# A change to a kernel

A Trainium2 kernel in raw Bass. Each change is traced through the code before it is run; then its result is given, and at the end why.

## The inputs

The reference program's inputs, by name, type and shape:

~~~text
x: float32 [4, 512, 512]
ctx_1024: float32 [4, 512, 256]
L0_attn_w_q: float32 [512, 512]
L0_attn_w_k: float32 [512, 512]
L0_attn_w_v: float32 [512, 512]
L0_attn_w_o: float32 [512, 512]
L0_xattn_in_proj_w: float32 [512, 256]
L0_xattn_conv_w: float32 [512, 4]
L0_xattn_conv_b: float32 [512]
L0_xattn_x_proj_w: float32 [48, 512]
L0_xattn_dt_proj_w: float32 [512, 16]
L0_xattn_dt_proj_b: float32 [512]
L0_xattn_A_log: float32 [512, 16]
L0_xattn_D: float32 [512]
L0_ffn_router_w: float32 [8, 512]
L0_ffn_w_gate: float32 [8, 352, 512]
L0_ffn_w_up: float32 [8, 352, 512]
L0_ffn_w_down: float32 [8, 512, 352]
~~~

## The kernel

This version passes the check below. Parts that the changes do not touch are left out, as marked.

~~~python
from contextlib import ExitStack
import concourse.bass as bass
from concourse import mybir
P = 128
NB, S, E = 4, 512, 512
KT = E // P
TOK = NB * S
TT = TOK // P
TB = S // P
HD, HG = 32, 4
NG = 4
NST = 16
# ... lines 13 to 15 left out
DR = 16
NBC = 2 * NST
XR = 3 * NBC + DR
TURNS = NB * NG
NE, FI = 8, 352
FK = 3
# ... lines 22 to 26 left out
KB = 1024
# ... lines 28 to 37 left out
F16 = mybir.dt.float16
MAX_STEP = [[m for m in range(16) if 1 + m // 3 == n] for n in range(NST)]
# ... lines 40 to 51 stand in the diff
    def turn(self, i, per):
        self.at, self.n, self.per = i * per + self.done, 0, per
    def ended(self, turns):
        assert self.n == self.per, (self.n, self.per)
        self.done, self.n, self.per = self.done + turns * self.per, 0, None
        self.at = self.done
    def mark(self, ins):
        ins.then_inc(self.sem, 1)
        self.n += 1
        if self.per is None:
            self.done, self.at, self.n = self.done + 1, self.done + 1, 0
        return self.at + self.n
    def link(self, ins):
        self.eng.wait_ge(self.sem, self.mark(ins))
def apart(eng, steps):
    eng.sem_inc(steps, 1)
def decoder_layer(nc, x, ctx_t, w_attn_t, in_w_t, ssm_par, xp_t, dt_w_t, router_t, wg_t, wu_t, wd_t,
                  k_square, k_sel, k_shift, k_head, k_route, out):
    x_tok = x.rearrange("b (t p) c -> b p t c", p=P)
    with ExitStack() as ctx:
        base = (nc.sbuf_base + 63) // 64 * 64
        def at(name, offset, shape, dt):
            return nc.alloc_sbuf_tensor_at(name, shape, dt, offset=base + int(offset))
        def psum(name, shape, dt):
            return ctx.enter_context(nc.psum_tensor(name, shape, dt))
        def sem(name):
            return ctx.enter_context(nc.semaphore(name))
        o = 0
        def take(name, shape, dt, size):
            nonlocal o
            t = at(name, o, shape, dt)
            o += size
# ... lines 84 to 92 stand in the diff
        q16 = take("q16", [P, S], BF16, KB)
        k16 = take("k16", [P, S], BF16, KB)
        vf = take("vf", [P, TB, HG, HD + 1], F32, 2112)
        pT = take("pT", [P, NPT, S], F32, NPT * 2 * KB)
        sp_ab = take("sp_ab", [P, S], F32, 2 * KB)
        sp_ex = take("sp_ex", [P, S], F32, 2 * KB)
        sp_u1 = take("sp_u1", [P, S], F32, 2 * KB)
# ... lines 100 to 105 stand in the diff
        f_junk = at("f_junk", 0, [P, KT, E], F32)
        f_xc = at("f_xc", 8 * KB, [P, TB, E], F32)
        f_xm = at("f_xm", 16 * KB, [P, TB, E], F32)
        f_xq = at("f_xq", 24 * KB, [P, TB, E], BF16)
        f_dg = at("f_dg", 28 * KB, [P, TB, P], F32)
# ... lines 111 to 125 stand in the diff
        j_x = at("j_x", 128 * KB, [P, TB, E], F32)
        wT = at("wT", 136 * KB, [P, 4, KT, E], BF16)
        j_q = at("j_q", 136 * KB, [P, TB, E], BF16)
        j_qT = at("j_qT", 140 * KB, [P, KT, S], BF16)
        j_m = at("j_m", 144 * KB, [P, 2, E], F32)
# ... lines 131 to 136 left out
        maskK = take("maskK", [P, P], BF16, 256)
        triB = take("triB", [P, P], BF16, 256)
# ... lines 139 to 145 stand in the diff
        wstat = take("wstat", [P, 3, 4], F32, 64)
        cqk = take("cqk", [P, 2], F32, 64)
# ... lines 148 to 168 left out
        assert o <= 198 * KB + 256, o / KB
        xd = at("xd", 199 * KB, [XR, TOK], F32)
# ... lines 171 to 177 stand in the diff
        wd = at("wd", 88 * KB, [P, NE, FK, E], F32)
        e_x = at("e_x", 136 * KB, [P, 2, E], F32)
# ... lines 180 to 212 left out
        assert o <= 146 * KB, o / KB
        iota_e = c_route[:, 0:TT * NE].rearrange("p (t e) -> p t e", e=NE)
# ... lines 215 to 224 stand in the diff
        d_x = [sem(f"d_x{i}") for i in range(NB)]
        d_zero, d_route = sem("d_zero"), sem("d_route")
        consts, zeroed = sem("consts"), sem("zeroed")
        wabs_done, wsum_done, wt_done = sem("wabs_done"), sem("wsum_done"), sem("wt_done")
        dve_steps, act_steps, pool_steps = sem("dve_steps"), sem("act_steps"), sem("pool_steps")
# ... lines 230 to 247 stand in the diff
        d_jx, j_used, j_quant, j_tr, j_trev, j_proj, j_x1, j_stats, j_rstd, j_silu, j_zt, j_gate = map(
            sem, ("d_jx", "j_used", "j_quant", "j_tr", "j_trev", "j_proj", "j_x1", "j_stats", "j_rstd",
                  "j_silu", "j_zt", "j_gate"))
        j_stats2, j_rstd2, j_nm2, j_norm, j_nt, j_ntev, j_lg, j_lgev = map(
            sem, ("j_stats2", "j_rstd2", "j_nm2", "j_norm", "j_nt", "j_ntev", "j_lg", "j_lgev"))
# ... lines 253 to 257 left out
        d_ey = [sem("d_ey0"), sem("d_ey1")]
        hi_done, w_split, e_hi = sem("hi_done"), sem("w_split"), sem("e_hi")
        e_tr, e_trev, e_g, e_silu, e_act, e_at, e_atev, e_d, e_dev = map(
            sem, ("e_tr", "e_trev", "e_g", "e_silu", "e_act", "e_at", "e_atev", "e_d", "e_dev"))
        vf_ones = sem("vf_ones")
# ... lines 263 to 268 stand in the diff
            def load_w(w):
                sp.dma_start(w_stage[:, w], w_attn_t[w].rearrange("(k p) o -> p k o", p=P)).then_inc(d_w[w], 16)
            def load_x(b):
                sp.dma_start(xa[:, b * TB:(b + 1) * TB], x_tok[b]).then_inc(d_x[b], 16)
            def load_ctx(b):
                sp.dma_start(f_ctx[:, b], ctx_t[b].rearrange("(k p) l -> p k l", p=P)).then_inc(d_ctx[b > 0], 16)
# ... lines 275 to 281 stand in the diff
            sp.dma_start(in_w[:], in_w_t.rearrange("(k p) o -> p k o", p=P)).then_inc(d_ssm, 16)
            load_ctx(0)
            sp.dma_start(dt_w[:], dt_w_t).then_inc(d_ssm, 16)
            sp.dma_start(xp_w[:], xp_t.rearrange("(g p) c -> p g c", p=P)).then_inc(d_ssm, 16)
            sp.dma_start(rw[:], router_t.rearrange("(k p) e -> p k e", p=P)).then_inc(d_const, 16)
            for w in range(1, 4):
                load_w(w)
            for b in range(1, NB):
                load_x(b)
                load_ctx(b)
# ... lines 292 to 297 stand in the diff
                    sp.dma_start(wd[:, e, 0:FK - 1], wd_t[e, 0:(FK - 1) * P].rearrange("(f p) o -> p f o", p=P)).then_inc(d_wd, 16)
                    sp.dma_start(wd[0:FL, e, FK - 1], wd_t[e, (FK - 1) * P:FI]).then_inc(d_wd, 16)
            for b in range(NB):
                sp.wait_ge(j_used, b + 1)
                sp.dma_start(j_x[:], x_tok[b]).then_inc(d_jx, 16)
# ... lines 303 to 323 left out
            for c in range(4):
                sp.wait_ge(d_out[c], 16 * (TT // 4))
        @block.gpsimd
        def _(pool):
            own = Chain(pool, pool_own)
            nc.gpsimd.memset(zeros[:], 0.0).then_inc(zeroed, 1)
# ... lines 330 to 351 stand in the diff
                    own.link(nc.gpsimd.tensor_tensor(sp_ab[:], sp_u1[:], sp_one[:, 0:1].broadcast_to([P, S]), ALU.subtract))
                elif part == 1:
                    own.link(nc.gpsimd.tensor_tensor(sp_ex[:], sp_ex[:], sp_ab[:], ALU.subtract))
                elif part == 2:
                    pool.wait_ge(dt_relu, i)
                    own.link(nc.gpsimd.tensor_tensor(sp_ab[:], sp_ex[:], du[:, par_], ALU.add))
                elif part == 3:
                    pool.wait_ge(dt_ln, i)
                    own.link(nc.gpsimd.tensor_tensor(delta[:, par_], delta[:, par_], sp_ab[:], ALU.add))
                    pool.sem_inc(dt_done, 1)
                else:
                    nc.gpsimd.tensor_tensor(du[:, par_], delta[:, par_], uy[:, nx], ALU.mult).then_inc(du_done, 1)
            pool.wait_ge(dt_u1, 1)
# ... lines 365 to 383 stand in the diff
                pool.wait_ge(j_stats, b + 1)
                nc.gpsimd.tensor_tensor(rstd[:], vare[:], halfs[:], ALU.pow).then_inc(j_rstd, 1)
            def rstd_2(b):
                pool.wait_ge(j_stats2, b + 1)
                nc.gpsimd.tensor_tensor(rs2[:, bass.ts(b, TB)], vare[:], halfs[:], ALU.pow).then_inc(j_rstd2, 1)
# ... lines 389 to 403 left out
            for t in range(TT):
                if t >= 4:
                    pool.wait_ge(o_done, t - 3)
                for j in range(2):
                    pool.indirect_dma_start(
                        out=o_r[:, t % 4, j], out_offset=None, in_=slots_y,
                        in_offset=bass.IndirectOffsetOnAxis(ap=slot[:, j, t:t + 1], axis=0)).then_inc(g_row[t % 4], 16)
# ... lines 411 to 417 stand in the diff
            def magnitudes(w):
                act.wait_ge(d_w[w], 16)
                own.link(nc.scalar.activation(f_junk[:], w_stage[:, w], ACT.Abs, accum_out=wstat[:, 0, w:w + 1]))
                act.sem_inc(wabs_done, 1)
            magnitudes(0)
            def take_in(b, g):
                act.wait_ge(f_in, b * NG + g + 1)
                nc.scalar.activation(f_xp[:, g, DC - 1:], bank[3 + g % 2][:], ACT.Copy).then_inc(f_inev, 1)
            def first_tap(b, g):
                act.wait_ge(f_inev, b * NG + g + 3)
# ... lines 428 to 447 stand in the diff
            def take_xd(b):
                act.wait_ge(f_xd, b + 1)
                nc.scalar.activation(xd[:, bass.ts(b, S)], bank[5][0:XR, :], ACT.Copy).then_inc(f_xdev, 1)
            def front(b, before):
# ... lines 452 to 461 left out
                if before is None:
# ... lines 463 to 477 stand in the diff
                                         bank[t % 2].bitcast(BF16)[:, 0:E].rearrange("p (k c) -> p k c", k=KT),
# ... lines 479 to 486 stand in the diff
                silu_u(b, 3)
            front(0, None)
            with act.Fori(0, NB - 1) as i:
# ... lines 490 to 505 left out
            act.wait_ge(f_silu, NB * NG + 2)
            nc.scalar.preload_act_table_set("natural_log_exp_and_others")
            own.link(nc.scalar.activation(negA[:], par[:, :, DC + 3:], ACT.Exp))
            own.link(nc.scalar.activation(negA[:], negA[:], ACT.Copy, scale=-1.0))
            for part in range(4):
# ... lines 511 to 537 stand in the diff
                        apart(act, act_steps)
                        nc.scalar.activation(q16[:], qf[:], ACT.Copy).then_inc(q16_done, 1)
                        act.wait_ge(k_ev, it + 1)
                        apart(act, act_steps)
                        nc.scalar.activation(k16[:], kf[:], ACT.Copy).then_inc(k16_done, 1)
                        act.wait_ge(v_ps, it + 1)
                        for t in range(TB):
                            ins = nc.scalar.activation(vf[:, t, :, 0:HD],
                                                       ps_v[:, t * P:(t + 1) * P].rearrange("p (h d) -> p h d", d=HD),
                                                       ACT.Identity, scale=dqv[:, bass.ds(b * TB + t, 1)])
                        ins.then_inc(v_ev, 1)
                    if n == 1:
                        nc.scalar.activation(dt_wc[:], dt_w[:, bass.ds((it + 1) % NG * P, P)], ACT.Copy).then_inc(dtw_ev, 1)
                    for hh in QZ_STEP.get(n, []):
                        nc.scalar.activation(qz[hh % 2][:], qf[:], ACT.Copy, scale=headm[:, hh:hh + 1]).then_inc(qz_done, 1)
# ... lines 553 to 558 stand in the diff
                        hh, kt = i // TB, i % TB
                        w = S - kt * P
# ... lines 561 to 567 stand in the diff
            act.sem_inc(main_done, 1)
# ... lines 569 to 573 left out
            def gate(b, t):
                nc.scalar.activation(j_z[:, t], xa[:, b * TB + t], ACT.Silu, bias=nmean[:, t:t + 1],
                                     scale=rstd[:, t:t + 1]).then_inc(j_silu, 1)
            def norm(b):
# ... lines 578 to 581 left out
                for t in range(TB):
                    act.wait_ge(j_nt, b * TB + t + 1)
                    nc.scalar.activation(j_n[:, t % 2], xa[:, b * TB + t], ACT.Identity,
                                         bias=nm2[:, bass.ds(b * TB + t, 1)],
                                         scale=rs2[:, bass.ds(b * TB + t, 1)]).then_inc(j_norm, 1)
# ... lines 587 to 656 left out
        def _(pe):
# ... lines 658 to 666 left out
            def project_in(b, g):
                pe.wait_ge(f_inev, b * NG + g + 1)
                for k in range(KC):
                    last = mm(bank[3 + g % 2][:], in_w[:, k, g * P:(g + 1) * P], f_ctx[:, b, k],
                              start=k == 0, stop=k == KC - 1)
                last.then_inc(f_in, 1)
            def project_xd(b):
                pe.wait_ge(f_silu, b * NG + NG + 2)
                pe.wait_ge(f_xdev, b + 1)
                for g in range(NG):
                    last = mm(bank[5][0:XR, :], xp_w[:, g], uy[:, b * NG + g], start=g == 0, stop=g == NG - 1)
                last.then_inc(f_xd, 1)
            def front(b, before):
# ... lines 680 to 685 left out
                for t in range(TB):
                    pe.wait_ge(f_quant, b * TB + t + 1)
                    pe.wait_ge(f_trev, b * TB + t + 1)
                    for k in range(KT):
                        last = nc.tensor.transpose(bank[t % 2].bitcast(BF16)[:, k * P:(k + 1) * P],
# ... lines 691 to 697 left out
            mm(bank[7][:, 0:3], onesF[:], wstat[:, 0, 1:], start=True, stop=True).then_inc(wsum_done, 1)
            pe.wait_ge(d_ctx[1], 16 * (NB - 1))
            with pe.Fori(0, NB - 1) as i:
                front(i + 1, i)
            pe.wait_ge(f_trev, TT + 2)
# ... lines 703 to 720 stand in the diff
                        last = mm(ps_y[:, t * P:(t + 1) * P], hC[:, n % NHC, t * P:(t + 1) * P], identF[:],
                                  start=n == 0 and t == 0, stop=n == NST - 1, is_transpose=True, skip_group_check=True)
                    last.then_inc(y_acc, 1)
# ... lines 724 to 755 left out
                def values(i):
                    hh, kt = i // TB, i % TB
                    pe.wait_ge(exp_done, it * 16 + i + 2)
                    if kt == 0 and hh >= 2:
                        pe.wait_ge(o_ev, it * HG + hh + 1)
                    for qt in range(kt, TB):
                        last = mm(ps_o[hh % 2][:, qt * (HD + 1):(qt + 1) * (HD + 1)], pT[:, i % NPT, (qt - kt) * P:(qt - kt + 1) * P],
# ... lines 763 to 775 stand in the diff
                            mm(ps_y[:, t * P:(t + 1) * P], Du[:, t * P:(t + 1) * P], identF[:], start=False, stop=False,
                               is_transpose=True, skip_group_check=True)
                    if n == 0:
# ... lines 779 to 781 left out
                        for k in range(KT):
                            last = mm(ps_misc[:], wT[:, 0, k, bass.ds(g * P, P)], xqT[:, k, bass.ds(b * S, S)],
# ... lines 784 to 786 left out
                        for k in range(KT):
                            last = mm(ps_k[:], wT[:, 1, k, bass.ds(g * P, P)], xqT[:, k, bass.ds(b * S, S)],
                                      start=k == 0, stop=k == KT - 1)
                        last.then_inc(k_ps, 1)
                        for t in range(TB):
                            for k in range(KT):
                                last = mm(ps_v[:, t * P:(t + 1) * P], xqT[:, k, bass.ds(b * S + t * P, P)],
# ... lines 794 to 797 left out
                    if n == MT_STEP:
                        pe.wait_ge(mhl_done, it + 1)
                        pe.wait_ge(dt_abs, it + 2)
                        for t in range(TB):
                            last = nc.tensor.transpose(ps_misc.bitcast(BF16)[0:2 * HG, t * P:(t + 1) * P],
# ... lines 803 to 808 left out
                    if n == 3:
                        pe.wait_ge(q_ev, it + 1)
# ... lines 811 to 820 stand in the diff
                    pe.wait_ge(j_quant, b * TB + t + 1)
                    pe.wait_ge(j_trev, b * TB + t + 1)
                    for k in range(KT):
                        last = nc.tensor.transpose(bank[t % 2].bitcast(BF16)[:, k * P:(k + 1) * P],
                                                   j_q[:, t, k * P:(k + 1) * P], identB[:])
                    last.then_inc(j_tr, 1)
            def project(b):
                for t in range(TB):
                    pe.wait_ge(j_trev, b * TB + t + 3)
                    pe.wait_ge(j_x1, b * TB + t + 1)
                    for k in range(KT):
                        last = mm(bank[2 + t % 2][:], j_qT[:, k, t * P:(t + 1) * P], wT[:, 3, k],
                                  start=k == 0, stop=k == KT - 1)
                    last.then_inc(j_proj, 1)
            def gate_t(b, tiles):
                for t in tiles:
                    pe.wait_ge(j_silu, b * TB + t + 1)
                    pe.wait_ge(j_gate, b * TB + (t - 1 if t == 3 else 1))
                    for k in range(KT):
                        last = nc.tensor.transpose(ps_z[t % 3][:, k * P:(k + 1) * P], j_z[:, t, k * P:(k + 1) * P],
                                                   identF[:])
                    last.then_inc(j_zt, 1)
            def route(b):
                def logits(t):
                    pe.wait_ge(j_ntev, b * TB + t + 3)
                    for k in range(KT):
                        last = mm(bank[7][:, t * NE:(t + 1) * NE], j_nT[:, t % 2, k * P:(k + 1) * P], rw[:, k],
# ... lines 848 to 894 left out
            def act_t(j, c):
                pe.wait_ge(e_act, j + 3)
                pe.wait_ge(e_atev, j + 1)
                for f in range(FK):
                    w = P if f < FK - 1 else FL
                    last = nc.tensor.transpose(bank[5][0:w, f * P:(f + 1) * P], e_a[:, c, f * P:f * P + w], identF[:])
                last.then_inc(e_at, 1)
            def down(j, c, e):
                pe.wait_ge(e_atev, j + 2)
                pe.wait_ge(e_dev, j + 1)
                for f in range(FK):
                    w = P if f < FK - 1 else FL
                    last = mm(bank[6 + c][:], e_aT[0:w, c, f], wd[0:w, e, f], start=f == 0, stop=f == FK - 1)
# ... lines 908 to 928 left out
        @block.vector
# ... lines 930 to 947 stand in the diff
                own.link(v.reciprocal(wstat[:, 2, r], wstat[:, 1, r]))
                for w in range(w_0, w_0 + ws):
                    own.link(v.tensor_scalar(w_stage[:, w], w_stage[:, w], wstat[:, 2, w:w + 1], 1.0, ALU.mult, ALU.min))
                    own.link(v.tensor_scalar(w_stage[:, w], w_stage[:, w], -1.0, ROUND, ALU.max, ALU.add))
# ... lines 952 to 962 left out
            def quantise_x(b):
# ... lines 964 to 974 left out
                for t in range(TB):
                    last = v.tensor_scalar(f_dg[:, t], identF[:], dq[:, bass.ds(b * TB + t, 1)], None, ALU.mult)
                last.then_inc(f_diag, 1)
            def convolve(b, g):
                dve.wait_ge(f_tap, b * NG + g + 1)
                for j in range(1, DC):
                    ins = v.scalar_tensor_tensor(out=f_cv[:, g % 2], in0=f_xp[:, g, j:j + S], scalar=par[:, g, j:j + 1],
                                                 in1=f_cv[:, g % 2], op0=ALU.mult, op1=ALU.add)
# ... lines 983 to 1000 stand in the diff
                convolve(b, 1)
# ... lines 1002 to 1013 left out
            for b in range(1, NB):
                dve.wait_ge(d_x[b], 16)
            with dve.Fori(0, NB - 1) as i:
                own.turn(i, FRONT_DVE)
# ... lines 1018 to 1048 stand in the diff
                    own.link(v.reciprocal(rden[:, hh], po[:, :, HD]))
# ... lines 1050 to 1064 stand in the diff
                                               in1=scale_row[:, bass.ts(b, S)], op0=ALU.mult, op1=ALU.mult).then_inc(q_ev, 1)
                        dve.wait_ge(k_ps, it + 1)
                        v.tensor_tensor(kf[:], ps_k[:], scale_row[:, bass.ts(b, S)], ALU.mult).then_inc(k_ev, 1)
# ... lines 1068 to 1071 left out
                    if n == 6:
                        dve.wait_ge(max_done, it * 16 + 16)
                        own.link(v.tensor_copy(mhl[:, :, 0:HG], mx[:]))
# ... lines 1075 to 1082 stand in the diff
            dve.sem_inc(main_done, 1)
            def stats(b, done):
                apart(dve, dve_steps)
# ... lines 1086 to 1281 left out
    a["k_sel"] = np.tile(np.eye(NBC, dtype=f), (3, 1))
# ... lines 1283 to 1299 left out
~~~

## The check

Each version is built for the chip and then run in the instruction-level simulator with its race detector on. The run must end, and the outputs must be finite and agree with the reference within bounds. A version can fail by a data race, a semaphore race, a deadlock, NaN or inf, wrong values, a read of memory that it has not written, or a refusal by the build. The simulator fills memory that was never written with NaN and refuses most reads of bytes that still belong to an earlier tile.

## Change 1, to the kernel above

~~~diff
--- before.py
+++ after.py
@@ -40,12 +40,14 @@
 AT_STEP = [[i for i in range(16) if 8 + i // 2 == n] for n in range(NST)]
 QZ_STEP = {3: [0], 4: [1], 10: [2], 12: [3]}
 HEAD_STEP = [11, 13, 14, NST]
-SUM_FIRST, SUM_LAST = 9, 14
-NSUM = SUM_LAST - SUM_FIRST + 1
-NACC = NST - NSUM
+DVE_DBU = [6, 7, 8, 9, 10, 11, 12, 13]
+POOL_DBU = [n for n in range(NST) if n not in DVE_DBU]
+NDV, NPL = len(DVE_DBU), len(POOL_DBU)
+LAG = 3
 DELTA_STEP = [7, 9, 10, 12, 13]
 MT_STEP = 7
-NDA, NBS, NH, NHC, NPT = 4, 4, 3, 4, 3
+NDA, NDB, NBB, NCC, NH, NHC, NPT = 2, 4, 4, 8, 4, 4, 3
+AHEAD = 3
 class Chain:
     def __init__(self, eng, sem):
         self.eng, self.sem, self.done, self.at, self.n, self.per = eng, sem, 0, 0, 0, None
@@ -84,9 +86,9 @@
             return t
         delta = take("delta", [P, 2, S], F32, 4 * KB)
         du = take("du", [P, 2, S], F32, 4 * KB)
-        dA = take("dA", [P, NDA, S], F32, NDA * 2 * KB)
-        dBu = take("dBu", [P, NDA, S], F32, NDA * 2 * KB)
-        Bs = take("Bs", [P, NBS, S], F32, NBS * 2 * KB)
+        dBu = take("dBu", [P, NDB, S], F32, NDB * 2 * KB)
+        Bs = [take(f"Bs{s}", [P, S], F32, 2 * KB) for s in range(AHEAD, NBB)]
+        Cs = [take(f"Cs{s}", [P, S], F32, 2 * KB) for s in range(AHEAD, NCC)]
         hC = take("hC", [P, NHC, S], F32, NHC * 2 * KB)
         qf = take("qf", [P, S], F32, 2 * KB)
         kf = take("kf", [P, S], F32, 2 * KB)
@@ -100,6 +102,7 @@
         sp_one = take("sp_one", [P, 1], F32, 32)
         dt_wc = take("dt_wc", [XR, P], F32, 512)
         mT = take("mT", [P, S], BF16, KB)
+        o = 60 * KB
         xqT = take("xqT", [P, KT, TOK], BF16, 16 * KB)
         scale_row = take("scale_row", [P, TOK], F32, 8 * KB)
         assert o <= 86 * KB, o
@@ -111,15 +114,13 @@
         f_ctx = at("f_ctx", 30 * KB, [P, NB, KC, S], F32)
         f_xp = at("f_xp", 46 * KB, [P, NG, S + DC - 1], F32)
         f_cv = at("f_cv", 55 * KB, [P, 2, S], F32)
-        f_r1 = at("f_r1", 134 * KB, [P, S], F32)
         uy = at("uy", 88 * KB, [P, TURNS, S], F32)
         w_stage = at("w_stage", 88 * KB, [P, 4, KT, E], F32)
-        bcs = at("bcs", 120 * KB, [3 * NBC, TOK], BF16)
-        dt_w = at("dt_w", 124 * KB, [XR, E], F32)
         in_w = at("in_w", 126 * KB, [P, KC, E], F32)
-        h = at("h", 126 * KB, [P, NH, S], F32)
+        h = at("h", 124 * KB, [P, NH, S], F32)
         xp_w = at("xp_w", 130 * KB, [P, NG, XR], F32)
-        Du = at("Du", 134 * KB, [P, S], F32)
+        dt_w = at("dt_w", 134 * KB, [XR, E], F32)
+        Du = sp_u1
         qz = [at("qz0", 86 * KB, [P, S], F32), at("qz1", 132 * KB, [P, S], F32)]
         zeros = at("zeros", 132 * KB, [P, E], F32)
         j_z = at("j_z", 120 * KB, [P, TB, E], F32)
@@ -139,7 +140,8 @@
         onesF = take("onesF", [P, P], F32, 512)
         onesB = take("onesB", [P, P], BF16, 256)
         headm = take("headm", [P, HG], F32, 32)
-        sel = take("sel", [3 * NBC, NBC, P], BF16, 8 * KB)
+        Cs = [take(f"Cs{s}", [P, S], F32, 2 * KB) for s in range(AHEAD)] + Cs
+        Bs = [take("Bs0", [P, S], F32, 2 * KB)] + [at(f"Bs{s}", (118 + 2 * s) * KB, [P, S], F32) for s in range(1, AHEAD)] + Bs
         shift = take("shift", [P, HG, P], BF16, KB)
         par = take("par", [P, NG, DC + 3 + NST], F32, 384)
         negA = take("negA", [P, NG, NST], F32, 256)
@@ -171,7 +173,6 @@
         j_n = at("j_n", 199 * KB, [P, 2, E], F32)
         j_nT = at("j_nT", 203 * KB, [P, 2, E], F32)
         c_sq = at("c_sq", 84 * KB, [P, 4, P], F32)
-        c_sel = at("c_sel", 86 * KB, [3 * NBC, NBC], F32)
         c_shift = at("c_shift", 199 * KB, [P, HG, P], F32)
         wg = at("wg", 0, [P, NE, KT, FI], F32)
         wu = at("wu", 44 * KB, [P, NE, KT, FI], F32)
@@ -215,10 +216,11 @@
         keep_c = c_route[:, TT * NE:2 * TT * NE].rearrange("p (e t) -> p e t", t=TT)
         tile_no = c_route[:, 2 * TT * NE:].rearrange("p (j e) -> p j e", e=NE)
         bank = [psum(f"bank{i}", [P, 512], F32) for i in range(8)]
-        ps_misc, ps_sc, ps_o, ps_y, ps_C, ps_B = bank[0], bank[1:3], [bank[0], bank[3]], bank[4], bank[5:7], bank[7]
+        ps_misc, ps_sc, ps_o, ps_y, ps_du, ps_dA = bank[0], bank[1:3], [bank[0], bank[3]], bank[4], bank[5], bank[6:8]
         ps_k, ps_v, ps_max = bank[1], bank[2], bank[1:4]
         ps_z = bank[4:7]
         slots_x = nc.dram_tensor("slots_x", (TILES * P, E), F32, kind="Internal").ap()
+        bc_rows = nc.dram_tensor("bc_rows", (NBC, TOK), F32, kind="Internal").ap()
         slots_y = nc.dram_tensor("slots_y", (TILES * P, E), F32, kind="Internal").ap()
         d_const, d_ssm, d_ctx = sem("d_const"), sem("d_ssm"), [sem("d_ctx0"), sem("d_ctx1")]
         d_w = [sem(f"d_w{i}") for i in range(4)]
@@ -230,18 +232,19 @@
         dve_own, act_own, pool_own = sem("dve_own"), sem("act_own"), sem("pool_own")
         f_stats, f_rstd, f_centred, f_quant, f_tr, f_trev, f_diag, f_row, f_rowev = map(
             sem, ("f_stats", "f_rstd", "f_centred", "f_quant", "f_tr", "f_trev", "f_diag", "f_row", "f_rowev"))
-        f_in, f_inev, f_conv, f_silu, f_xd, f_xdev, f_split = map(
-            sem, ("f_in", "f_inev", "f_conv", "f_silu", "f_xd", "f_xdev", "f_split"))
-        f_tap, bc_1, bc_2, rest_1, rest_2 = map(sem, ("f_tap", "bc_1", "bc_2", "rest_1", "rest_2"))
+        f_in, f_inev, f_conv, f_silu, f_xd, f_xdev, f_tap = map(
+            sem, ("f_in", "f_inev", "f_conv", "f_silu", "f_xd", "f_xdev", "f_tap"))
+        d_rows = [sem(f"d_rows{b}") for b in range(NB)]
+        d_B = [sem(f"d_B{s}") for s in range(NBB)]
+        d_C = [sem(f"d_C{s}") for s in range(NCC)]
         dt_ps, dt_abs, dt_exp, dt_u1, dt_ln, dt_relu, dt_done, du_done = map(
             sem, ("dt_ps", "dt_abs", "dt_exp", "dt_u1", "dt_ln", "dt_relu", "dt_done", "du_done"))
-        dA_done, B_ps, B_ev, dBu_done, scan_done, C_ps, hC_done, y_acc, y_ev, Du_done = map(
-            sem, ("dA_done", "B_ps", "B_ev", "dBu_done", "scan_done", "C_ps", "hC_done", "y_acc",
+        dA_done, dBu_pool, dBu_dve, dup_done, scan_done, hC_done, y_acc, y_ev, Du_done = map(
+            sem, ("dA_done", "dBu_pool", "dBu_dve", "dup_done", "scan_done", "hC_done", "y_acc",
                   "y_ev", "Du_done"))
         q_ps, q_ev, k_ps, k_ev, v_ps, v_ev, s_ps, max_done, mhl_done, mT_ps, mT_ev = map(
             sem, ("q_ps", "q_ev", "k_ps", "k_ev", "v_ps", "v_ev", "s_ps", "max_done", "mhl_done",
                   "mT_ps", "mT_ev"))
-        sum_done = sem("sum_done")
         q16_done, k16_done, qz_done = sem("q16_done"), sem("k16_done"), sem("qz_done")
         st_ps, exp_done, pv_done, o_ev, dtw_ev = map(sem, ("st_ps", "exp_done", "pv_done", "o_ev", "dtw_ev"))
         main_done = sem("main_done")
@@ -263,6 +266,16 @@
         g_row = [sem(f"g_row{i}") for i in range(4)]
         o_done = sem("o_done")
         d_out = [sem(f"d_out{i}") for i in range(4)]
+        def wait_dBu(eng, it, n):
+            before, n = n // NST, n % NST
+            if n in DVE_DBU:
+                eng.wait_ge(dBu_dve, it * NDV + (before + 1) * NDV + DVE_DBU.index(n) + 1)
+            else:
+                eng.wait_ge(dBu_pool, it * NPL + (before + 1) * NPL + POOL_DBU.index(n) + 1)
+        def wait_B(eng, it, n):
+            eng.wait_ge(d_B[n % NBB], it * (NST // NBB * 16) + (n // NBB + 1) * 16)
+        def wait_C(eng, it, n):
+            eng.wait_ge(d_C[n % NCC], it * (NST // NCC * 16) + (n // NCC + 1) * 16)
         block = ctx.enter_context(nc.Block())
         @block.sync
         def _(sp):
@@ -275,7 +288,6 @@
             load_w(0)
             sp.dma_start(c_sq[:], k_square.rearrange("k p c -> p k c")).then_inc(d_const, 16)
             load_x(0)
-            sp.dma_start(c_sel[:], k_sel).then_inc(d_const, 16)
             sp.dma_start(c_shift[:], k_shift).then_inc(d_const, 16)
             sp.dma_start(headm[:], k_head).then_inc(d_const, 16)
             sp.dma_start(par[:], ssm_par.rearrange("(g p) c -> p g c", p=P)).then_inc(d_ssm, 16)
@@ -292,6 +304,34 @@
             sp.wait_ge(zeroed, 1)
             sp.dma_start(slots_x.rearrange("(t p) c -> p t c", p=P),
                          zeros[:, None, :].broadcast_to([P, TILES, E])).then_inc(d_zero, 16)
+            def load_B(n, b):
+                sp.dma_start(Bs[n % NBB][:], bc_rows[n:n + 1, bass.ds(b * S, S)].broadcast_to([P, S])).then_inc(d_B[n % NBB], 16)
+            def load_C(n, b):
+                sp.dma_start(Cs[n % NCC][:], bc_rows[NST + n:NST + n + 1, bass.ds(b * S, S)].broadcast_to([P, S])).then_inc(d_C[n % NCC], 16)
+            for b in range(NB):
+                sp.wait_ge(f_xdev, b + 2)
+                sp.dma_start(bc_rows[:, b * S:(b + 1) * S], xd[0:NBC, b * S:(b + 1) * S]).then_inc(d_rows[b], 16)
+                if b == 0:
+                    sp.wait_ge(d_rows[0], 16)
+                    for n in range(AHEAD):
+                        load_B(n, 0)
+                        load_C(n, 0)
+            for b in range(1, NB):
+                sp.wait_ge(d_rows[b], 16)
+            sp.wait_ge(f_silu, NB * NG + 2)
+            sp.wait_ge(f_trev, TT + 2)
+            sp.wait_ge(f_rowev, NB + 1)
+            def load_turn(it, steps):
+                for n in steps:
+                    k = n + AHEAD
+                    b = (it + k // NST) // NG
+                    wait_dBu(sp, it, k - NBB)
+                    load_B(k % NST, b)
+                    sp.wait_ge(hC_done, it * NST + k + 1)
+                    load_C(k % NST, b)
+            with sp.Fori(0, TURNS - 1) as it:
+                load_turn(it, range(NST))
+            load_turn(TURNS - 1, range(NST - AHEAD))
             sp.wait_ge(main_done, 4)
             def load_wd(experts):
                 for e in experts:
@@ -330,22 +370,14 @@
             nc.gpsimd.memset(onesF[:], 1.0).then_inc(consts, 1)
             nc.gpsimd.memset(onesB[:], 1.0).then_inc(consts, 1)
             own.link(nc.gpsimd.memset(halfs[:], -0.5))
-            pool.sem_inc(dBu_done, NBS)
+            pool.sem_inc(hC_done, NCC)
+            pool.sem_inc(dBu_pool, NPL)
             def deviation(b):
                 pool.wait_ge(f_stats, b + 1)
                 nc.gpsimd.tensor_tensor(rstd[:], vare[:], halfs[:], ALU.pow).then_inc(f_rstd, 1)
             deviation(0)
             with pool.Fori(0, NB - 1) as i:
                 deviation(i + 1)
-                cols = bass.ts(i, S)
-                pool.wait_ge(bc_1, i + 1)
-                apart(pool, pool_steps)
-                nc.gpsimd.tensor_tensor(f_r1[0:3 * NBC], xd[0:3 * NBC, cols], bcs[:, cols], ALU.subtract).then_inc(rest_1, 1)
-                pool.wait_ge(bc_2, i + 1)
-                apart(pool, pool_steps)
-                nc.gpsimd.tensor_tensor(f_r1[2 * NBC:3 * NBC], f_r1[2 * NBC:3 * NBC], bcs[2 * NBC:, cols],
-                                        ALU.subtract).then_inc(rest_2, 1)
-                pool.wait_ge(rest_2, i + 1)
             def softplus_end(nx, par_, i, part):
                 if part == 0:
                     pool.wait_ge(dt_u1, i)
@@ -365,19 +397,36 @@
             own.link(nc.gpsimd.memset(sp_one[:], 1.0))
             for part in range(5):
                 softplus_end(0, 0, 1, part)
-            with pool.Fori(0, TURNS // 2) as pair:
-              own.turn(pair, 8)
-              for c in range(2):
-                it = pair * 2 + c
-                pool.wait_ge(du_done, it + 1)
+            def drive(it, n, c):
+                wait_B(pool, it, n)
+                pool.wait_ge(scan_done, it * NST + n - NDB + 1 + NDB)
+                nc.gpsimd.tensor_tensor(dBu[:, n % NDB], du[:, c], Bs[n % NBB][:], ALU.mult).then_inc(dBu_pool, 1)
+            def times_C(it, n):
+                pool.wait_ge(scan_done, it * NST + n + 1 + NDB)
+                wait_C(pool, it, n)
+                pool.wait_ge(y_acc, it * NST + n - NHC + 1 + NHC)
+                nc.gpsimd.tensor_tensor(hC[:, n % NHC], h[:, n % NH], Cs[n % NCC][:], ALU.mult).then_inc(hC_done, 1)
+            def turn(it, c, last):
                 for n in range(NST):
-                    pool.wait_ge(B_ev, it * NST + n + 2)
-                    pool.wait_ge(scan_done, it * NST + n + 1)
-                    nc.gpsimd.tensor_tensor(dBu[:, n % NDA], du[:, c], Bs[:, n % NBS],
-                                            ALU.mult).then_inc(dBu_done, 1)
+                    if n + 1 in POOL_DBU:
+                        drive(it, n + 1, c)
+                    if n == NST - 1 and not last:
+                        pool.wait_ge(du_done, it + 2)
+                        drive(it + 1, 0, 1 - c)
+                    if n >= 1:
+                        times_C(it, n - 1)
                     if n in DELTA_STEP:
                         softplus_end((it + 1) % TURNS, 1 - c, it + 2, DELTA_STEP.index(n))
-            own.ended(TURNS // 2)
+                times_C(it, NST - 1)
+            pool.wait_ge(du_done, 1)
+            drive(0, 0, 0)
+            with pool.Fori(0, TURNS // 2 - 1) as pair:
+                own.turn(pair, 8)
+                turn(pair * 2, 0, False)
+                turn(pair * 2 + 1, 1, False)
+            own.ended(TURNS // 2 - 1)
+            turn(TURNS - 2, 0, False)
+            turn(TURNS - 1, 1, True)
             pool.wait_ge(du_done, TURNS + 1)
             pool.sem_inc(main_done, 1)
             def rstd_1(b):
@@ -411,7 +460,7 @@
         @block.scalar
         def _(act):
             own = Chain(act, act_own)
-            for free, count in ((B_ev, 1), (exp_done, 1), (y_ev, 1), (f_trev, 2), (f_rowev, 1), (f_inev, 2),
+            for free, count in ((exp_done, 1), (y_ev, 1), (f_trev, 2), (f_rowev, 1), (f_inev, 2),
                                 (f_xdev, 1), (f_silu, 2), (j_trev, 2), (j_ntev, 2), (d_ey[0], 16),
                                 (d_ey[1], 16)):
                 act.sem_inc(free, count)
@@ -428,20 +477,6 @@
                 act.wait_ge(f_silu, b * NG + g + 1)
                 nc.scalar.activation(f_cv[:, g % 2], f_xp[:, g, 0:S], ACT.Identity, bias=par[:, g, DC:DC + 1],
                                      scale=par[:, g, 0:1]).then_inc(f_tap, 1)
-            def bc_first(b):
-                act.wait_ge(f_xdev, b + 2)
-                apart(act, act_steps)
-                nc.scalar.activation(bcs[:, bass.ts(b, S)], xd[0:3 * NBC, bass.ts(b, S)], ACT.Copy).then_inc(bc_1, 1)
-            def bc_second(b):
-                act.wait_ge(rest_1, b + 1)
-                apart(act, act_steps)
-                for rows in (slice(NBC, 2 * NBC), slice(2 * NBC, 3 * NBC)):
-                    ins = nc.scalar.activation(bcs[rows, bass.ts(b, S)], f_r1[rows], ACT.Copy)
-                ins.then_inc(bc_2, 1)
-            def bc_third(b):
-                act.wait_ge(rest_2, b + 1)
-                apart(act, act_steps)
-                nc.scalar.activation(bcs[2 * NBC:, bass.ts(b, S)], f_r1[2 * NBC:3 * NBC], ACT.Copy).then_inc(f_split, 1)
             def silu_u(b, g):
                 act.wait_ge(f_conv, b * NG + g + 1)
                 nc.scalar.activation(uy[:, b * NG + g], f_cv[:, g % 2], ACT.Silu).then_inc(f_silu, 1)
@@ -463,15 +498,12 @@
                     magnitudes(1)
                 else:
                     take_xd(before)
-                    bc_first(before)
                 silu_u(b, 0)
                 first_tap(b, 2)
                 silu_u(b, 1)
                 first_tap(b, 3)
                 if before is None:
                     magnitudes(2)
-                else:
-                    bc_second(before)
                 for t in range(TB):
                     act.wait_ge(f_tr, b * TB + t + 1)
                     nc.scalar.activation(xqT[:, :, bass.ds(b * S + t * P, P)],
@@ -479,8 +511,6 @@
                                          ACT.Copy).then_inc(f_trev, 1)
                 if before is None:
                     magnitudes(3)
-                else:
-                    bc_third(before)
                 act.wait_ge(f_row, b + 1)
                 nc.scalar.activation(scale_row[:, bass.ts(b, S)], bank[2][:], ACT.Copy).then_inc(f_rowev, 1)
                 silu_u(b, 2)
@@ -511,27 +541,26 @@
                 softplus_mid(0, 1, 0, part)
             take_xd(NB - 1)
             act.wait_ge(d_zero, 16)
-            act.wait_ge(f_split, NB)
             act.wait_ge(vf_ones, 1)
-            act.wait_ge(B_ps, 1)
-            nc.scalar.activation(Bs[:, 0], ps_B[:], ACT.Copy).then_inc(B_ev, 1)
             act.wait_ge(dt_done, 1)
             for n in range(2):
-                nc.scalar.activation(dA[:, n], delta[:, 0], ACT.Exp, scale=negA[:, 0, n:n + 1]).then_inc(dA_done, 1)
+                nc.scalar.activation(ps_dA[n][:], delta[:, 0], ACT.Exp, scale=negA[:, 0, n:n + 1]).then_inc(dA_done, 1)
+            act.wait_ge(du_done, 1)
+            act.wait_ge(f_xdev, NB + 1)
+            nc.scalar.activation(ps_du[:], du[:, 0], ACT.Copy).then_inc(dup_done, 1)
             with act.Fori(0, TURNS) as it:
                 b, g = it // NG, it % NG
                 for n in range(NST):
-                    act.wait_ge(B_ps, it * NST + n + 2)
-                    act.wait_ge(dBu_done, it * NST + n + 2)
-                    nc.scalar.activation(Bs[:, (n + 1) % NBS], ps_B[:], ACT.Copy).then_inc(B_ev, 1)
                     if n == NST - 2:
                         act.wait_ge(dt_done, it + 2)
-                    act.wait_ge(scan_done, it * NST + n + 3)
+                    act.wait_ge(scan_done, it * NST + n + 2 - NDA + 1 + NDB)
                     nx = it if n < NST - 2 else it + 1
-                    nc.scalar.activation(dA[:, (n + 2) % NDA], delta[:, nx % 2], ACT.Exp,
+                    apart(act, act_steps)
+                    nc.scalar.activation(ps_dA[(n + 2) % NDA][:], delta[:, nx % 2], ACT.Exp,
                                          scale=negA[:, nx % NG, (n + 2) % NST:(n + 2) % NST + 1]).then_inc(dA_done, 1)
                     if n == 0:
-                        act.wait_ge(y_acc, it * NACC + NHC)
+                        act.wait_ge(dt_done, it + 1)
+                        apart(act, act_steps)
                         nc.scalar.activation(Du[:], uy[:, it], ACT.Identity,
                                              scale=par[:, g, DC + 2:DC + 3]).then_inc(Du_done, 1)
                         act.wait_ge(q_ev, it + 1)
@@ -553,6 +582,8 @@
                     if n == MT_STEP:
                         act.wait_ge(mT_ps, it + 1)
                         nc.scalar.activation(mT[0:2 * HG], ps_misc.bitcast(BF16)[0:2 * HG, 0:S], ACT.Copy).then_inc(mT_ev, 1)
+                    if n == 6:
+                        act.wait_ge(y_acc, it * NST + 3 + NHC)
                     if 4 <= n < 8:
                         softplus_mid((it + 1) % NG, it + 2, (it + 1) % 2, n - 4)
                     for i in AT_STEP[n]:
@@ -561,7 +592,11 @@
                         act.wait_ge(st_ps, it * 16 + i + 1)
                         act.wait_ge(pv_done, it * 16 + (i + 1 if i else NPT))
                         nc.scalar.activation(pT[:, i % NPT, 0:w], ps_sc[i % 2][:, 0:w], ACT.Exp).then_inc(exp_done, 1)
-                act.wait_ge(y_acc, it * NACC + NACC + NHC)
+                act.wait_ge(du_done, it + 2)
+                act.wait_ge(dBu_dve, it * NDV + 2 * NDV)
+                apart(act, act_steps)
+                nc.scalar.activation(ps_du[:], du[:, (it + 1) % 2], ACT.Copy).then_inc(dup_done, 1)
+                act.wait_ge(y_acc, it * NST + NST + NHC)
                 apart(act, act_steps)
                 nc.scalar.activation(uy[:, it], ps_y[:], ACT.Copy).then_inc(y_ev, 1)
             act.wait_ge(y_ev, TURNS + 1)
@@ -703,18 +738,12 @@
             mm(ps_misc[:], dt_w[:, 0:P], xd[:, 0:S], start=True, stop=True).then_inc(dt_ps, 1)
             project_xd(NB - 1)
             pe.wait_ge(f_xdev, NB + 1)
-            pe.wait_ge(f_split, 1)
             pe.wait_ge(wt_done, 4)
             pe.wait_ge(vf_ones, 1)
-            mm(ps_B[:], sel[:, 0], bcs[:, 0:S], start=True, stop=True).then_inc(B_ps, 1)
             with pe.Fori(0, TURNS) as it:
                 b, g = it // NG, it % NG
-                pe.wait_ge(f_split, (it + 1) % TURNS // NG + 1)
                 def accumulate(n):
-                    if n == SUM_LAST:
-                        pe.wait_ge(sum_done, it * NSUM + NSUM + 1)
-                    else:
-                        pe.wait_ge(hC_done, it * NST + n + 3)
+                    pe.wait_ge(hC_done, it * NST + n + 1 + NCC)
                     if n == 0:
                         pe.wait_ge(y_ev, it + 1)
                     for t in range(TB):
@@ -763,13 +792,8 @@
                                   vf[:, kt, hh], start=kt == 0 and qt == 0, stop=kt == qt, skip_group_check=True)
                     last.then_inc(pv_done, 1)
                 for n in range(NST):
-                    pe.wait_ge(B_ev, it * NST + n + 2)
-                    b_n = b if n < NST - 1 else (it + 1) % TURNS // NG
-                    mm(ps_B[:], sel[:, (n + 1) % NST], bcs[:, bass.ds(b_n * S, S)], start=True, stop=True).then_inc(B_ps, 1)
-                    pe.wait_ge(hC_done, it * NST + n + 1)
-                    mm(ps_C[n % 2][:], sel[:, NST + n], bcs[:, bass.ds(b * S, S)], start=True, stop=True).then_inc(C_ps, 1)
-                    if 2 <= n < SUM_FIRST + 1:
-                        accumulate(n - 2)
+                    if n >= LAG:
+                        accumulate(n - LAG)
                     if n == 4:
                         pe.wait_ge(Du_done, it + 1)
                         for t in range(TB):
@@ -811,10 +835,11 @@
                         pe.wait_ge(dtw_ev, it + 1)
                         mm(ps_misc[:], dt_wc[:], xd[:, bass.ds((it + 1) % TURNS // NG * S, S)],
                            start=True, stop=True).then_inc(dt_ps, 1)
-                accumulate(14)
+                accumulate(NST - 3)
+                accumulate(NST - 2)
                 values(15)
-                accumulate(15)
-            pe.wait_ge(y_acc, TURNS * NACC + NHC)
+                accumulate(NST - 1)
+            pe.wait_ge(y_acc, TURNS * NST + NHC)
             pe.sem_inc(main_done, 1)
             def rows_t(b):
                 for t in range(TB):
@@ -930,18 +955,17 @@
         def _(dve):
             own = Chain(dve, dve_own)
             v = nc.vector
-            for free, count in ((scan_done, NDA), (hC_done, 2), (o_ev, 2), (sum_done, 1), (j_x1, 2), (j_gate, 1), (j_used, 1),
+            for free, count in ((scan_done, NDB), (dBu_dve, NDV), (o_ev, 2), (j_x1, 2), (j_gate, 1), (j_used, 1),
                                 (j_lgev, 1), (e_trev, 1), (e_act, 2), (e_atev, 1), (e_dev, 2)):
                 dve.sem_inc(free, count)
             own.link(v.memset(f_xp[:, :, 0:DC - 1], 0.0))
-            dve.wait_ge(d_const, 80)
+            dve.wait_ge(d_const, 64)
             v.tensor_copy(identF[:], c_sq[:, 0])
             v.tensor_copy(identB[:], c_sq[:, 0])
             v.tensor_copy(maskQ[:], c_sq[:, 1])
             v.tensor_copy(maskK[:], c_sq[:, 2])
             v.tensor_copy(triB[:], c_sq[:, 3])
-            v.tensor_copy(shift[:], c_shift[:])
-            v.tensor_copy(sel[:], c_sel[:, :, None].broadcast_to([3 * NBC, NBC, P])).then_inc(consts, 1)
+            v.tensor_copy(shift[:], c_shift[:]).then_inc(consts, 1)
             def ternary(ws, sums, w_0):
                 r = slice(w_0, w_0 + ws)
                 own.link(v.tensor_scalar(wstat[:, 1, r], sums, 1.0 / (E * E), 1e-5, ALU.mult, ALU.max))
@@ -983,18 +1007,6 @@
                     if j < DC - 1:
                         own.link(ins)
                 ins.then_inc(f_conv, 1)
-            def split_bc(b):
-                dve.wait_ge(f_xdev, b + 2)
-                apart(dve, dve_steps)
-                cols = bass.ts(b, S)
-                own.link(v.tensor_copy(bcs[:, cols], xd[0:3 * NBC, cols]))
-                own.link(v.tensor_tensor(f_r1[0:3 * NBC], xd[0:3 * NBC, cols], bcs[:, cols], ALU.subtract))
-                apart(dve, dve_steps)
-                own.mark(v.tensor_copy(bcs[NBC:2 * NBC, cols], f_r1[NBC:2 * NBC]))
-                own.link(v.tensor_copy(bcs[2 * NBC:, cols], f_r1[2 * NBC:3 * NBC]))
-                own.link(v.tensor_tensor(f_r1[2 * NBC:3 * NBC], f_r1[2 * NBC:3 * NBC], bcs[2 * NBC:, cols], ALU.subtract))
-                apart(dve, dve_steps)
-                v.tensor_copy(bcs[2 * NBC:, cols], f_r1[2 * NBC:3 * NBC]).then_inc(f_split, 1)
             def front(b):
                 stats_x(b)
                 convolve(b, 0)
@@ -1018,31 +1030,17 @@
                 front(i + 1)
             own.ended(NB - 1)
             own.link(v.tensor_scalar(dqv[:], dq[:], wstat[:, 1, 2:3], None, ALU.mult))
-            split_bc(NB - 1)
+            dve.wait_ge(f_silu, NB * NG + 2)
             v.memset(mT[:], 0.0)
             v.memset(vf[:, :, :, HD:], 1.0).then_inc(vf_ones, 1)
             with dve.Fori(0, TURNS) as it:
                 own.turn(it, 1 + HG)
                 b, g = it // NG, it % NG
-                def times_C(n):
-                    dve.wait_ge(scan_done, it * NST + n + 1 + NDA)
-                    dve.wait_ge(C_ps, it * NST + n + 1)
-                    before = n - NHC + (NST if n < NHC else 0)
-                    if SUM_FIRST - 1 <= before < SUM_LAST:
-                        if n < NHC:
-                            dve.wait_ge(sum_done, it * NSUM + 1)
-                        else:
-                            dve.wait_ge(sum_done, it * NSUM + before - SUM_FIRST + 3)
-                    elif n < NHC:
-                        dve.wait_ge(y_acc, it * NACC + NHC - (NST - 1 - before))
-                    else:
-                        dve.wait_ge(y_acc, it * NACC + NHC + before + 1)
-                    v.tensor_tensor(hC[:, n % NHC], h[:, n % NH], ps_C[n % 2][:], ALU.mult).then_inc(hC_done, 1)
-                def add_before(n):
-                    dve.wait_ge(hC_done, it * NST + n + 3)
-                    if n > SUM_FIRST:
-                        dve.wait_ge(sum_done, it * NSUM + n - SUM_FIRST + 1)
-                    v.tensor_tensor(hC[:, n % NHC], hC[:, n % NHC], hC[:, (n - 1) % NHC], ALU.add).then_inc(sum_done, 1)
+                def drive(n):
+                    wait_B(dve, it, n)
+                    dve.wait_ge(dup_done, it + 1)
+                    dve.wait_ge(scan_done, it * NST + n - NDB + 1 + NDB)
+                    v.tensor_tensor(dBu[:, n % NDB], ps_du[:], Bs[n % NBB][:], ALU.mult).then_inc(dBu_dve, 1)
                 def head_out(hh):
                     dve.wait_ge(pv_done, it * 16 + (hh + 1) * TB + NPT)
                     po = ps_o[hh % 2][:, 0:TB * (HD + 1)].rearrange("p (t d) -> p t d", d=HD + 1)
@@ -1050,15 +1048,13 @@
                     v.tensor_tensor(xa[:, bass.ts(b, TB), bass.ds(g * P + hh * HD, HD)], po[:, :, 0:HD],
                                     rden[:, hh, :, None].broadcast_to([P, TB, HD]), ALU.mult).then_inc(o_ev, 1)
                 for n in range(NST):
-                    dve.wait_ge(hC_done, it * NST + (n if n else 2))
+                    if n + 1 in DVE_DBU:
+                        drive(n + 1)
+                    dve.wait_ge(hC_done, it * NST + n - NH + 1 + NCC)
                     dve.wait_ge(dA_done, it * NST + n + 1)
-                    dve.wait_ge(dBu_done, it * NST + n + 1 + NBS)
-                    v.tensor_tensor_scan(h[:, n % NH], dA[:, n % NDA], dBu[:, n % NDA], 0.0,
+                    wait_dBu(dve, it, n)
+                    v.tensor_tensor_scan(h[:, n % NH], ps_dA[n % NDA][:], dBu[:, n % NDB], 0.0,
                                          ALU.mult, ALU.add).then_inc(scan_done, 1)
-                    if n >= 1:
-                        times_C(n - 1)
-                    if SUM_FIRST <= n - 2 <= SUM_LAST:
-                        add_before(n - 2)
                     if n == 0:
                         dve.wait_ge(q_ps, it + 1)
                         v.scalar_tensor_tensor(out=qf[:], in0=ps_misc[:], scalar=cqk[:, 0:1],
@@ -1075,8 +1071,6 @@
                         v.tensor_tensor(mhl[:, :, HG:], mx[:], mhl[:, :, 0:HG], ALU.subtract).then_inc(mhl_done, 1)
                     if n in HEAD_STEP:
                         head_out(HEAD_STEP.index(n))
-                add_before(NST - 2)
-                times_C(NST - 1)
                 head_out(HG - 1)
             own.ended(TURNS)
             dve.wait_ge(o_ev, TURNS * HG + 2)
~~~

### Trace

1. Hunks in order.
 - Constants: DVE_DBU = 6..13, POOL_DBU = 0..5, 14, 15, so NDV = NPL = 8; NDA 2, NDB 4, NBB 4, NCC 8, NH 4, AHEAD 3, LAG 3.
 - SBUF: dA goes; Bs and Cs become lists of 2 KiB tiles; o is set to 60 KiB before xqT; h moves to 124, dt_w to 134; Du aliases sp_u1; bcs, f_r1, sel, c_sel go.
 - PSUM: ps_du is bank 5, ps_dA banks 6 and 7. DRAM: bc_rows.
 - Semaphores: the split family, B_*, dBu_done, C_ps, sum_done go; d_rows, d_B, d_C, dBu_pool, dBu_dve, dup_done come, plus three wait helpers.
 - SP: stores xd rows, then streams B and C rows in a loop.
 - Pool: drives dBu for its steps and forms hC. Act: Exp into PSUM, du copied to PSUM. PE: B and C matmuls go, accumulate trails by 3. DVE: scans, and drives steps 6..13.

2. Space. delta 0-4, du 4-8, dBu 8-16, Bs3 16-18, Cs3..7 18-28, hC 28-36, qf/kf 36-40, q16/k16 40-42, vf to 44K+64, pT to 50K+64, sp_* to 54K+64, sp_one +32, dt_wc +512, mT to 55K+608. That lies below 60K. xqT 60-76, scale_row 76-84: under 86K. Cs0..2 and Bs0 take exactly sel's 8 KiB; Bs1 and Bs2 sit at 120-124 and h at 124-132, clear of each other.

3. Do the moved tiles meet live front buffers?
 - mT (54K+608 on) crosses f_cv at 55K, and vf crosses f_ctx (30-46K if KC is 2). DVE now has `dve.wait_ge(f_silu, NB * NG + 2)` before both memsets. All Silu reads of f_cv are then done, and each depended through f_tap and f_inev on the PE read of f_ctx.
 - sp_ab..sp_u1 cross f_xp, which ends at 46K + 8240 = 54K+48. Act writes them after its own f_silu wait. sp_one starts at 54K+64, outside.
 - Bs3 and Cs3..7 cross f_xm and f_xq. SP waits f_silu 18, f_trev TT+2 and f_rowev NB+1 before load_turn, so the PE reads of f_xq have been evacuated.
 - h slots 1 to 3 cross in_w and xp_w. The first scan waits dA_done, which Act gives only after `take_xd(NB - 1)`, so the last project_xd is finished.

4. Constants: d_const now gets c_sq, c_shift, headm and rw, 4 × 16 = 64; the wait is 64. Left-out waits on d_const cannot be checked.

5. bc_rows. `sp.wait_ge(f_xdev, b + 2)` with one initial credit means take_xd(b) finished. Rows 0:32 hold B (0..15) and C (16..31), matching `NST + n`. Could a load read a row before its store lands? The skill's DMA page says two DMAs on one engine are unordered without a completion wait; `sp.wait_ge(d_rows[0], 16)` and the loop over d_rows give that wait.

6. d_B and d_C counts. Slot 0 of B takes n = 0, 4, 8, 12: wait_B asks 16, 32, 48, 64, then 64 more per turn. Turn 0 preloads n = 0..2; load_turn begins at k = 3. At k = 3, wait_dBu(it, -1) gives before = -1, n = 15: it*8 + 8, the initial credit at it = 0, and drive 15 of the previous turn later. At k = 16, n = 12: dBu_dve ≥ it*8 + 15, drive 12 of this turn. For C, `hC_done, it * NST + k + 1` with 8 credits means times_C(k - 8) is done, the same slot. Two loads on one semaphore are never in flight together, since each next one follows a reader that waited for the full 16. The last turn loads k = 3..15 and leaves nothing unread.

7. dBu slots. Pool's drive waits scan_done it*16 + n + 1 with 4 credits: scan n-4 is done, and n%4 is its slot. Pool's order 0..5, 14, 15, next 0 matches POOL_DBU.index. At step 15 `pool.wait_ge(du_done, it + 2)` precedes the next turn's drive 0. The scan waits dBu by wait_dBu, so readers are covered.

8. h, hC, y. Scan n waits hC_done it*16 + n + 5: times_C(n-4), slot n%4 of 4. times_C waits y_acc it*16 + n + 1: with 4 credits (the old final wait was TURNS*NACC+NHC) this is accumulate(n-4). accumulate(n) waits hC_done it*16 + n + 9: times_C(n). PE gives 0..12 inside the loop, then 13, 14, 15; all sixteen once.

9. PSUM. Bank (n+2)%2 is rewritten after scan_done it*16 + n + 5, scan n complete, while scan n+1 reads the other bank. ps_du is rewritten after dBu_dve it*8 + 16, all eight DVE drives; DVE's drive waits dup_done it+1. The PSUM page makes any two engines on a bank × quadrant a collision; these waits keep them apart. Bank 5's earlier user ends at `act.wait_ge(f_xdev, NB + 1)`. Operands: scan and DVE drive each take one PSUM and one SBUF input; Pool touches SBUF only.

10. Is the Du alias safe? Act writes it at step 0 after dt_done it+1, so Pool's read of sp_u1 and the ln are over. PE reads it at n = 4. Act's next sp_u1 write belongs to the dt_u1 part of softplus_mid, whose body is left out; semaphore order and Pool's first wait (step 7) suit part 2 at n = 6. There `act.wait_ge(y_acc, it * NST + 3 + NHC)` asks accumulate(2), which PE issues at n = 5 after the Du transposes. The tensor engine page says MATMULs complete in program order, so this holds.

11. Act lost its dBu_done wait, yet it rewrites du[(it+1)%2] mid-turn. Old readers are Pool drives of turn it-1 and Act's own copy into ps_du for that turn; Act has waited scan 0 of turn it, which follows scan 15, which waited drive 15, and follows DVE's drives of turn it-1, which waited dup_done. Closed.

12. Cycles. Act n = 6 needs accumulate(2), so times_C(2) at Pool step 3 and scan 2: all earlier. Pool step 7 needs Act n = 6. Act n = 14 needs Pool step 12, needing scan 11, whose dA came at Act n = 9. Turn end: Act waits du_done (Pool 13), dBu_dve (DVE step 12), then y_acc of 15; PE needs exp of n = 15, already issued. Next scan 0 uses dA from Act 14 and dBu from Pool 15. times_C(15) needs accumulate(11). No loop.

13. Chain bookkeeping: Pool links four per turn, 8 per pair; `own.ended(TURNS // 2 - 1)` covers 7 pairs and turns 14, 15 run unrolled with per None. DVE still has 1 + HG links.
 Pool's main_done may precede times_C(15), but PE's waits y_acc 260, which implies it, and SP waits for 4.

14. Weighing: no fault was found. The riskiest new access is sp_u1 doubling as Du, closed by the n == 6 y_acc wait; next is the early reuse of front buffers, closed by SP's three waits and DVE's f_silu wait. What remains is unseen code: softplus_mid's parts, front use of banks 6 and 7, and left-out waits on d_const. The forecast is a pass.

Verdict before the run: it passes the check (chance of passing: 75 in 100).

### Result

The version passed the check. It also gave the right result on a Trainium2 chip.

## Why change 1 passed

A near version failed with a data race:

~~~text
RaceCondition: Single-core race (core 0)
READ(f_cv_80) without proper synchronization with prior op WRITE(xqT_71) which is Activation instruction #18, but this READ is only synchronized with Activation instructions through #16.
Prior Instruction I-1535 : ACT Activation wait:S[f_tr]>=1 out=[dt.bfloat16@xqT_71_set:[[8192, 128], [2048, 4], [1, 128]]] in=[dt.bfloat16@bank0_set:[[1024, 128], [1, 512]], 0, 1, 0] func=ActivationFunctionType.Copy  update:S[f_trev]++1
[cut]
~~~

From that version to this one:

~~~diff
--- before.py
+++ after.py
@@ -103,4 +103,5 @@
         dt_wc = take("dt_wc", [XR, P], F32, 512)
         mT = take("mT", [P, S], BF16, KB)
+        o = 60 * KB
         xqT = take("xqT", [P, KT, TOK], BF16, 16 * KB)
         scale_row = take("scale_row", [P, TOK], F32, 8 * KB)
@@ -546,4 +547,5 @@
                 nc.scalar.activation(ps_dA[n][:], delta[:, 0], ACT.Exp, scale=negA[:, 0, n:n + 1]).then_inc(dA_done, 1)
             act.wait_ge(du_done, 1)
+            act.wait_ge(f_xdev, NB + 1)
             nc.scalar.activation(ps_du[:], du[:, 0], ACT.Copy).then_inc(dup_done, 1)
             with act.Fori(0, TURNS) as it:
@@ -1029,4 +1031,5 @@
             own.ended(NB - 1)
             own.link(v.tensor_scalar(dqv[:], dq[:], wstat[:, 1, 2:3], None, ALU.mult))
+            dve.wait_ge(f_silu, NB * NG + 2)
             v.memset(mT[:], 0.0)
             v.memset(vf[:, :, :, HD:], 1.0).then_inc(vf_ones, 1)
~~~

The place where the near version broke is the SBUF address of `xqT`, which the front part writes while `f_cv` is still in use. From the printed sizes, `mT` ends at 57K+608 and `f_cv` spans 55K to 59K.

Without `o = 60 * KB`, `xqT` starts at 57K+608 and shares 1,440 bytes with the second slot of `f_cv`. The near version's message names that pair: a READ of `f_cv_80` not ordered after the WRITE of `xqT_71` by I-1535, the Activation copy that waits `S[f_tr]>=1`. The reader's line is cut; likely it is `convolve` or a Silu. With the line, `xqT` begins at 60K, past `f_cv`, so no wait is needed. The rule, from the code and the message: a write and another instruction's read of overlapping bytes need ordering.

The other two added lines cover further reuse; no run shows either alone (not run). `dve.wait_ge(f_silu, NB * NG + 2)` puts the memset of `mT` (56K+608 to 57K+608, inside `f_cv`) after all 16 Silus; 2 of the 18 counts are initial credit. `act.wait_ge(f_xdev, NB + 1)` waits for the last read of bank 5 before that bank becomes `ps_du`.

The trace in hindsight. The forecast was right. Steps 2 and 3 covered the decisive memory, with wrong addresses, and never compared the start of `xqT` with the end of `f_cv`.

Step 2, "sp_* to 54K+64": three 2 KiB tiles from 50K+64 end at 56K+64. "mT to 55K+608" carries the same slip: `mT` ends at 57K+608, which is still below 60K.

Step 3, "mT (54K+608 on)": it starts at 56K+608. "sp_ab..sp_u1 cross f_xp": `sp_u1` starts at 54K+64, past 54K+48, the trace's end for `f_xp`; it crosses `f_cv`. "sp_one starts at 54K+64, outside": it starts at 56K+64, inside `f_cv`; `pool.wait_ge(dt_u1, 1)` precedes its memset.

Steps 10, 11 and 12 rested partly on the left-out body of `softplus_mid`. The pass settles those doubts, and the `d_const` doubt, for the simulator; the chip run gave the right result.

To carry over. When SBUF tiles laid out by a running offset change in size or number, recompute the start of every later tile in bytes and compare it with the end of each fixed-offset buffer still live when that tile is first written.
